# A change to a kernel

A Trainium2 kernel in raw Bass. Each change is traced through the code before it is run; then its result is given, and at the end why.

## The inputs

From the reference program:

~~~python
kernel_name = 'mk_seq_postln_d1_jaxref_r4_906d6c'
~~~

The reference program's inputs, by name, type and shape:

~~~text
L0_attn_x: float32 [8, 512, 256]
L0_attn_W_in: float32 [256, 768]
L0_attn_b_in: float32 [768]
L0_attn_short_w: float32 [768, 3]
L0_attn_short_b: float32 [768]
L0_attn_W1: float32 [3, 64]
L0_attn_b1: float32 [64]
L0_attn_f1: float32 [64]
L0_attn_W2: float32 [64, 64]
L0_attn_b2: float32 [64]
L0_attn_f2: float32 [64]
L0_attn_W3: float32 [64, 256]
L0_attn_b3: float32 [256]
L0_attn_filter_bias: float32 [256]
L0_attn_W_out: float32 [256, 256]
L0_attn_b_out: float32 [256]
L0_ffn_gate_w: float32 [16, 256]
L0_ffn_w1: float32 [16, 128, 256]
L0_ffn_w3: float32 [16, 128, 256]
L0_ffn_w2: float32 [16, 256, 128]
L0_ffn_sw1: float32 [128, 256]
L0_ffn_sw3: float32 [128, 256]
L0_ffn_sw2: float32 [256, 128]
~~~

## The kernel

This version passes the check below. Parts that the changes do not touch are left out, as marked.

~~~python
from contextlib import ExitStack
import numpy as np
import concourse.bass as bass
from concourse import mybir
F32 = mybir.dt.float32
F32R = mybir.dt.float32r
I32 = mybir.dt.int32
U32 = mybir.dt.uint32
ALU = mybir.AluOpType
ACT = mybir.ActivationFunctionType
AXX = mybir.AxisListType.X
P = 128
B, L, D = 8, 512, 256
TT = L // P
DC = D // P
UC = 3 * DC
NF = L // 2 // P
HF = 64
E, TOPK, HID = 16, 4, 128
PARTS = TOPK + 1
NTOK = B * L
ROW = D + 2
UNROLL = 8
# ... lines 24 to 34 stand in the diff
GTILE.append(NTILE - GTILE[0])
# ... lines 36 to 42 stand in the diff
LOW = 1024
NPAD = (E + SPARE) * P
EPS = 1e-5
# ... lines 46 to 48 left out
def shape_constants():
# ... lines 50 to 66 left out
    step = np.where(np.arange(SEG) % E == E - 1, 1 - E, 1)
# ... lines 68 to 89 left out
def build(nc, io, out):
    ctx = ExitStack()
    with ctx:
        def sb(name, shape, dt=F32):
            return ctx.enter_context(nc.sbuf_tensor(name, shape, dt))
        def sem(name):
            return ctx.enter_context(nc.semaphore(name))
        rows_d = nc.dram_tensor("expert_rows", [NROWS, ROW], F32, kind="Internal").ap()
        parts_d = nc.dram_tensor("token_parts", [NTOK * PARTS + NPAD, D], F32, kind="Internal").ap()
# ... lines 99 to 102 left out
        w13_hi = sb("w13_hi", [P, W13], F32R)
# ... lines 104 to 106 left out
        bout = sb("bout", [P, D])
        ident = sb("ident", [P, P])
# ... lines 109 to 111 left out
        base0 = sb("base0", [P, E])
# ... lines 113 to 119 left out
        xtok = sb("xtok", [P, TT, D])
        r = sb("r", [P, TT, D])
        stats = sb("stats", [P, TT, 6])
        var = sb("var", [P, TT])
        mdiff = sb("mdiff", [P, TT])
        msum = sb("msum", [P, TT])
        sd = sb("sd", [P, TT])
        rstd = sb("rstd", [P, TT])
        nmr = sb("nmr", [P, TT])
        mhalf = sb("mhalf", [P, TT])
        x1 = [sb(f"x1_{q}", [P, TT, D]) for q in range(2)]
# ... lines 131 to 133 left out
        lg = sb("lg", [P, TT, E])
# ... lines 135 to 139 left out
        onehot = sb("onehot", [P, TT, TOPK, E])
        maskp = sb("maskp", [P, 2 * TT + 1, E])
        base = sb("base", [P, E])
        slot_e = sb("slot_e", [P, TT, E])
        slot_f = sb("slot_f", [P, TT * TOPK])
        slot = [sb(f"slot{q}", [P, TT * TOPK], U32) for q in range(2)]
        aT = sb("aT", [P, L])
        acc = sb("acc", [P, TT, D])
# ... lines 148 to 151 left out
        h1T = early[0:HF, 3 * L:4 * L]
        h2T = early[0:HF + 1, 4 * L:5 * L]
        fw1 = early[0:3, 5 * L:5 * L + HF]
# ... lines 155 to 170 stand in the diff
            def ab_(name, shape, dt=F32):
                return half.enter_context(nc.sbuf_tensor(name, shape, dt))
            def as_read(name, shape):
                with nc.sbuf_tensor(name, shape, F32) as place:
# ... lines 175 to 183 left out
            even = ab_("even", [P, NF, 2 * D])
# ... lines 185 to 198 left out
        goes = sb("goes", [P, RING], I32)
        ty = sb("ty", [P, UNROLL, D])
# ... lines 201 to 205 left out
        taT_lo = sb("taT_lo", [P, 2, 2, P], F32R)
        row_last = sb("row_last", [P, TT, TOPK, ROW])
        later = row_last[:, :, :, :].rearrange("p t k r -> p (t k r)")
# ... lines 209 to 215 stand in the diff
                             "ld_ffn", "ld_moe", "ld_route", "ld_dump"))
        ld_xT, ld_xhi, pool_xlo = sem("ld_xT"), sem("ld_xhi"), sem("pool_xlo")
        first_hi, first_lo = sem("first_hi"), sem("first_lo")
        ld_xtok = sem("ld_xtok")
        ln_bn, ln_mv, ln_var, ln_sd, ln_rstd, ln_nmr = (
            sem(n) for n in ("ln_bn", "ln_mv", "ln_var", "ln_sd", "ln_rstd", "ln_nmr"))
        k_mm, k_arg, k_sin, k_filt, k_fwd, k_even, k_sum, zeroed = (
            sem(n) for n in ("k_mm", "k_arg", "k_sin", "k_filt", "k_fwd", "k_even", "k_sum", "zeroed"))
        pe_u, pe_fwd, pe_y, pe_x1T, pe_gate, pe_h, pe_zT, pe_o, pe_sh, pe_rank = (
            sem(n) for n in ("pe_u", "pe_fwd", "pe_y", "pe_x1T", "pe_gate", "pe_h", "pe_zT", "pe_o",
                             "pe_sh", "pe_rank"))
        act_u, act_s, act_even, act_x1T, act_exp, act_silu, act_zT, act_x1, act_row = (
            sem(n) for n in ("act_u", "act_s", "act_even", "act_x1T", "act_exp", "act_silu", "act_zT", "act_x1", "act_row"))
# ... lines 229 to 231 left out
        pool_xb, pool_conv, pool_seen, dve_seen = (sem(n) for n in ("pool_xb", "pool_conv", "pool_seen", "dve_seen"))
        act_tap = sem("act_tap")
        scattered = sem("scattered")
        stored = [sem(f"stored{q}") for q in range(2)]
        cut_made, tabled, padded, tab_made, tab_ready = sem("cut_made"), sem("tabled"), sem("padded"), sem("tab_made"), sem("tab_ready")
        ld_xt = [sem(f"ld_xt{q}") for q in range(RING)]
        t_xT, t_h, t_aT, t_y = (sem(n) for n in ("t_xT", "t_h", "t_aT", "t_y"))
        t_xhi, t_xlo, t_sl, t_a, t_ahi, t_alo, t_yc, t_goes = (
            sem(n) for n in ("t_xhi", "t_xlo", "t_sl", "t_a", "t_ahi", "t_alo", "t_yc", "t_goes"))
        ld_w13 = [sem(f"ld_w13_{n}") for n in range(NPART)]
        ld_w2, lo_made = sem("ld_w2"), sem("lo_made")
# ... lines 243 to 248 stand in the diff
        ZEROED = 8 + UC
        BATCH_ROWS = 16 * TT * TOPK
        ORDER = [4, 5, 2, 3, 0, 1]
        VC = 2 * DC
# ... lines 253 to 258 stand in the diff
                body(i, i % 2, i // 2)
            with eng.Fori((first + 1) // 2, (end + 1) // 2) as h:
                body(2 * h - 1, 1, h - 1)
                body(2 * h, 0, h)
            for i in range(end, B + 1):
# ... lines 264 to 279 stand in the diff
            return isinstance(i, int) and i == 1
        def has_next(i):
            return not (isinstance(i, int) and i >= B - 1)
        def two_next(i):
            return not (isinstance(i, int) and i >= B - 2)
        def is_end(i):
            return isinstance(i, int) and i == B - 1
        def has_this(i):
            return not (isinstance(i, int) and i == B)
        def x1_bank(i, c):
# ... lines 290 to 296 stand in the diff
                    if b:
                        last(*b, 2 * j)
                        last(*b, 2 * j + 1)
            for g in range(first):
                group(g, g % 2, g // 2)
                if between:
                    between(g)
            with eng.Fori(first // 2, (NSUM if last else NTURN) // 2) as h:
                group(2 * h, 0, h)
                group(2 * h + 1, 1, h)
            if last:
                half = NSUM // 2
                group(NSUM, 0, half, 0, 0, 0)
                group(NSUM + 1, 1, half, 1, 1, 0)
                with eng.Fori(1, LAST_B // 2) as h:
                    group(2 * h + NSUM, 0, h + half, 2 * h, 0, h)
                    group(2 * h + NSUM + 1, 1, h + half, 2 * h + 1, 1, h)
            for j in range(AT_Y):
# ... lines 315 to 323 stand in the diff
                g, j, q, h = g - n, j - d + n * PAIRS, (q - n) % 2, h + (q - n) // 2 if (q - n) // 2 else h
            else:
                j = j - d
            if isinstance(g, int) and not 0 <= g < NTURN:
# ... lines 328 to 330 left out
        def _(sp):
            for dst, name in ((pe, "c_pe"), (fw1, "W1"), (fpar[:, :], "fpar")):
                sp.dma_start(dst, io[name]).then_inc(ld_net, 16)
# ... lines 334 to 354 left out
            def table_row(g):
                sp.wait_ge(tab_made, g + 1)
                for n, (tab, at) in enumerate(((tab_row, 0), (tab_e, 2 * AT_Y))):
                    at += g * GTILE[0]
                    sp.dma_start(tab[0:1, at:at + GTILE[g]], tab_col[g][0:GTILE[g], n:n + 1]).then_inc(tab_ready, 16)
            def pad(e, at):
                sp.dma_start(rows_d[bass.ds(at, P), :].bitcast(I32), io["c_pad"][e * P:(e + 1) * P, :]).then_inc(padded, 16)
            def body(i, q, h):
                if two_next(i):
# ... lines 364 to 370 stand in the diff
                    k = E // NPART
                    for n in range(NPART):
                        sp.dma_start(w13_lo[:, n * PART:(n + 1) * PART].bitcast(F32).rearrange("p (e c n) -> p e c n", e=k, c=DC),
# ... lines 374 to 378 left out
                    table_row(0)
                if has_next(i):
                    sp.wait_ge(dve_r, 2 * (i + 1))
                    sp.dma_start(xtok[:, :, :], io["x"][i + 1].rearrange("(t p) d -> p t d", p=P)
# ... lines 383 to 390 left out
            def turn(g, j, q, h, *b):
                if not back(g, j, q, h, 0):
                    return
                if j == 0:
# ... lines 395 to 399 left out
                    first_row[:] = load_several(sp, tab_row[0:1, bass.ds(g * UNROLL, UNROLL)], UNROLL,
                                                f"row{len(calls)}", NROWS - P)
                after(sp, t_a, 2 * (g * PAIRS + j + 1) - RING)
                for u in (2 * j, 2 * j + 1):
                    sp.dma_start(xt[:, q * UNROLL + u, :], rows_d[bass.ds(first_row[u], P), :]).then_inc(ld_xt[q * UNROLL + u], 16)
                if isinstance(g, int) and 3 <= g < 3 + SPREAD:
                    pad_one(g, j)
            def pad_one(g, j):
                n = UNROLL
                if j == 0:
                    calls.append(g)
                    pad_at[:] = load_several(sp, pad_row[0:1, (g - 3) * n:(g - 2) * n], n, f"pad{len(calls)}", NROWS - P)
# ... lines 412 to 427 stand in the diff
                    if not is0(b):
                        sp.wait_ge(ln_bn, TT * (B + b - 1) + t + 1)
# ... lines 430 to 441 stand in the diff
            def round_x(i):
                after(pool, pe_u, UC * i)
                pool.dma_start(xT_hi[:, :, :], io["xT"][i].rearrange("(c p) t -> p c t", p=P)).then_inc(ld_xhi, 16)
            def rest_x(i):
                pool.wait_ge(ld_xT, 16 * (i + 1))
                pool.wait_ge(ld_xhi, 16 * i)
                nc.gpsimd.tensor_tensor(out=xT_lo[:, :, :], in0=xT[:, :, :], in1=xT_hi[:, :, :].bitcast(F32),
                                        op=ALU.subtract).then_inc(pool_xlo, 1)
            def add_bias(i):
                pool.wait_ge(ld_xtok, 16 * (i + 1))
                nc.gpsimd.tensor_tensor(out=xtok[:, :, :], in0=xtok[:, :, :],
                                        in1=bout[:, :].unsqueeze(1).broadcast_to([P, TT, D]),
                                        op=ALU.add).then_inc(pool_xb, 1)
            def conv_x0(i, q):
                for c in range(DC):
                    dst = x0[q][:, c, :]
# ... lines 458 to 491 left out
            def scatter(n, q, src):
                pool.indirect_dma_start(
                    out=rows_d, out_offset=bass.IndirectOffsetOnAxis(ap=slot[q][:, n:n + 1], axis=0),
                    in_=src[:, n // TOPK, n % TOPK, :], in_offset=None).then_inc(scattered, 16)
            batches(pool, body, 3, B - 3)
            def turn(g, j, q, h, *b):
                pair = back(g, j, q, h, AT_Y)
                if pair:
# ... lines 500 to 503 left out
                    for u in (2 * v, 2 * v + 1):
                        pool.indirect_dma_start(
                            out=parts_d,
# ... lines 507 to 519 stand in the diff
            def forward(f, src, done, i=0):
                for s in range(2):
                    if f == 1 and s == 1:
                        after(pe_e, dve_slot, SLOT_N * (i - 1))
                    ps = bank[SUMS[f][s]]
                    for part in range(2):
                        for t in range(2):
                            mm = te_.matmul(ps[:, part * D:(part + 1) * D],
                                            fwd[:, 2 * s + t, part * NF * P + f * P:part * NF * P + (f + 1) * P],
                                            src[:, 2 * s + t, :], start=(t == 0), stop=(t == 1))
                    mm.then_inc(done, 1)
            def project_u(i, pieces=range(UC)):
                for n in pieces:
# ... lines 533 to 542 left out
                    for c in range(DC):
                        for part, (w, x) in enumerate(((w_in_hi, xT_hi), (w_in_lo, xT_hi), (w_in_hi, xT_lo))):
                            mm = te_.matmul(bank[n % 2][:, :], w[:, c, m * P:(m + 1) * P], x[:, c, :],
                                            start=(c == 0 and part == 0), stop=(c == DC - 1 and part == 2))
                    mm.then_inc(pe_u, 1)
            def transpose_z(i):
# ... lines 549 to 552 left out
                for t in range(TT):
                    at = t // 2 + (t % 2) * 2 * P
                    for c in range(DC):
                        mm = te_.transpose(bank[6 + t // 2][:, (t % 2) * D + c * P:(t % 2) * D + (c + 1) * P],
# ... lines 557 to 559 left out
            def project_out(i):
                pe_e.wait_ge(dve_y, DC * (i + 1))
                for t in range(TT):
                    for c in range(DC):
                        mm = te_.matmul(bank[4 + t // 2][:, (t % 2) * D:(t % 2 + 1) * D],
# ... lines 565 to 578 left out
            for t in range(TT):
                at = t // 2 + (t % 2) * 2 * P
                mm = te_.matmul(bank[2 + t // 2][:, (t % 2) * D:(t % 2 + 1) * D], h2T[:, at:at + 2 * P - 1:2],
# ... lines 582 to 678 left out
            def ranks(i, to):
# ... lines 680 to 682 left out
                for s in range(TT + 1):
                    at = TT - s
                    mm = te_.matmul(bank[to][:, 0:(TT + 1) * E], (ones if s else tri)[:, :],
# ... lines 686 to 702 left out
            def turn(g, j, q, h, *b):
# ... lines 704 to 706 left out
                if pair:
# ... lines 708 to 713 left out
                    for a in range(2):
                        mm = te_.transpose(bank[4 + v % 2][:, a * P:(a + 1) * P], ta[:, v % 2, a, :], ident[:, :])
                    mm.then_inc(t_aT, 1)
                pair = back(g, j, q, h, AT_H)
                if pair:
# ... lines 719 to 723 left out
                    for a in range(2):
                        e = expert[2 * (j - AT_H + AT_Y) + a]
                        for c in range(DC):
                            at = bass.ds(e * (DC * 2 * HID) + c * 2 * HID, 2 * HID)
                            mm = products((w13_hi[:, at], w13_lo[:, at]),
# ... lines 729 to 735 left out
                if pair:
                    for a in range(2):
                        at = q * UNROLL + 2 * j + a
                        pe_e.wait_ge(ld_xt[at], 16 * (h + 1))
                        for c in range(DC):
                            mm = te_.transpose(bank[j % 2][:, (a * DC + c) * P:(a * DC + c + 1) * P], xt[:, at, c * P:(c + 1) * P],
# ... lines 742 to 744 left out
                if pair:
                    _, v, _, _, k = pair
                    if isinstance(k, int) and k == 0:
                        pe_e.wait_ge(dve_acc, 2 * B)
                    pe_e.wait_ge(t_alo, k + 1)
                    for a in range(2):
                        at = bass.ds(expert[2 * j + a] * D, D)
                        mm = products((w2_hi[:, at], w2_lo[:, at]), (taT_hi[:, v % 2, a, :], taT_lo[:, v % 2, a, :]),
                                      bank[6 + v % 2][:, a * D:(a + 1) * D], True, True)
                    mm.then_inc(t_y, 1)
            def second_table(g):
                if g == 2:
                    pe_e.wait_ge(tab_ready, 64)
            def sum_one(b, t):
# ... lines 759 to 773 stand in the diff
            sc.dma_start(w_in[:, :, :], io["W_in"].rearrange("(c p) n -> p c n", p=P)).then_inc(ld_win, 16)
            sc.dma_start(chan[:, :], io["chan"]).then_inc(ld_chan, 16)
            act.wait_ge(zeroed, ZEROED)
            sc.activation(sd[:, :], mhalf[:, :], ACT.Sin).then_inc(first_hi, 1)
            act.wait_ge(ld_win, 16)
            for c in range(DC):
                sc.copy(w_in_hi[:, c, :], w_in[:, c, :]).then_inc(first_hi, 1)
            act.wait_ge(ld_xT, 16)
            sc.copy(xT_hi[:, :, :], xT[:, :, :]).then_inc(first_hi, 1)
# ... lines 783 to 786 left out
            def short_conv(i, q):
                def first_tap(n):
# ... lines 789 to 796 left out
                    dst = (x0[q], x1c, vc)[m // DC][:, m % DC, :]
                    sc.activation(dst, up[n][:, 0:L], ACT.Identity, bias=s_b[:, m:m + 1],
                                  scale=tap(0, m)).then_inc(act_s, 1)
# ... lines 800 to 820 left out
            def store_acc(i, q):
                act.wait_ge(dve_acc, 2 * (i + 1))
                sc.dma_start(parts_d[bass.ds(i * L * PARTS, L * PARTS), :].rearrange("(t p k) d -> p t k d", p=P, k=PARTS)[:, :, TOPK, :],
                             acc[:, :, :]).then_inc(stored[q], 16)
# ... lines 825 to 894 left out
            def turn(g, j, q, h, *b):
# ... lines 896 to 909 left out
                if pair:
                    g_, v, _, _, k = pair
                    act.wait_ge(t_xT, k + 1)
                    sc.copy(xtT_hi[:, v % 2, :, :, :].rearrange("p a c t -> p (a c t)"), bank[v % 2][:, :]).then_inc(t_xhi, 1)
                    for u in (2 * v, 2 * v + 1):
                        after(act, res_out[u], 16 * (g_ - 1))
                    at = q * UNROLL + 2 * v
                    sc.copy(goes[:, at:at + 2], xt[:, at:at + 2, D + 1].bitcast(I32)).then_inc(t_goes, 1)
                pair = back(g, j, q, h, AT_Y)
                if pair:
                    g_, v, _, _, k = pair
                    act.wait_ge(t_y, k + 1)
                    for u in (2 * v, 2 * v + 1):
                        after(act, res_out[u], 16 * g_)
                    sc.copy(ty[:, 2 * v:2 * v + 2, :].rearrange("p a d -> p (a d)"), bank[6 + v % 2][:, :]).then_inc(t_yc, 1)
# ... lines 925 to 953 stand in the diff
            ve.memset(ones[:, :], 1.0).then_inc(zeroed, 1)
            for q in range(UC):
                ve.memset(up[q][:, 0:2], 0.0).then_inc(zeroed, 1)
            ve.memset(h2T[HF:HF + 1, :], 1.0).then_inc(zeroed, 1)
            ve.memset(cuts[:, :, :], 0.0).then_inc(zeroed, 1)
            ve.memset(edge[:, :, :], 0.0).then_inc(zeroed, 1)
            ve.memset(mhalf[:, :], -0.5).then_inc(zeroed, 1)
# ... lines 961 to 977 left out
            def conv(i, n):
                m = ORDER[n]
                dst = (None, x1c, vc)[m // DC][:, m % DC, :]
# ... lines 981 to 988 left out
            def fold(n, f, src, copied, dst, done):
                dve.wait_ge(src, 2 * (NF * n + f + 1))
                dve.wait_ge(copied, NF * n + f + 1)
                odd = bank[SUMS[f][1]][:, :]
# ... lines 993 to 996 left out
            def norm_var(n):
                even, odd = stats[:, :, 0:3], stats[:, :, 3:6]
                dve.wait_ge(ln_bn, TT * (n + 1))
                ve.tensor_tensor(mdiff[:, :], even[:, :, 1], odd[:, :, 1], ALU.subtract).then_inc(ln_mv, 1)
                ve.tensor_tensor(msum[:, :], even[:, :, 1], odd[:, :, 1], ALU.add).then_inc(ln_mv, 1)
                ve.tensor_tensor(var[:, :], even[:, :, 2], odd[:, :, 2], ALU.add).then_inc(ln_mv, 1)
                dve.wait_ge(ln_mv, 5 * n + 1)
                ve.tensor_tensor(mdiff[:, :], mdiff[:, :], mdiff[:, :], ALU.mult).then_inc(ln_mv, 1)
                dve.wait_ge(ln_mv, 5 * n + 3)
                ve.tensor_scalar(var[:, :], var[:, :], 1.0 / D, EPS, ALU.mult, ALU.add).then_inc(ln_mv, 1)
                dve.wait_ge(ln_mv, 5 * (n + 1))
                ve.scalar_tensor_tensor(var[:, :], mdiff[:, :], 0.25, var[:, :], ALU.mult, ALU.add).then_inc(ln_var, 1)
# ... lines 1009 to 1061 left out
            def body(i, q, h):
# ... lines 1063 to 1073 left out
                if has_this(i):
                    after(dve, pe_o, 2 * i)
                    for c in range(DC):
                        dve.wait_ge(pe_y, DC * i + c + 1)
                        dve.wait_ge(pool_conv, 2 * DC * (i + 1))
                        ve.scalar_tensor_tensor(yx[:, c, :].rearrange("p (m s) -> p m s", s=2),
                                                bank[4 + c][:, :].rearrange("p (s m) -> p m s", s=2), f_bias[:, c:c + 1],
                                                x0[q][:, c, :].rearrange("p (m s) -> p m s", s=2),
                                                ALU.add, ALU.mult).then_inc(dve_y, 1)
                if is_end(i):
                    slots(i, q, h, 6)
# ... lines 1085 to 1091 stand in the diff
                    low13(1)
                    return
                if not has_this(i):
# ... lines 1095 to 1120 left out
            def low13(n):
                if n % (PART // LOW) == 0:
                    dve.wait_ge(ld_w13[n // (PART // LOW)], 16)
                at = slice(n * LOW, (n + 1) * LOW)
                ve.tensor_tensor(w13_lo[:, at], w13_lo[:, at].bitcast(F32), w13_hi[:, at].bitcast(F32),
                                 ALU.subtract).then_inc(lo_made, 1)
            def low2(n):
                if n == 0:
                    dve.wait_ge(ld_w2, 16)
                at = slice(n * LOW, (n + 1) * LOW)
# ... lines 1131 to 1168 left out
            def slots(i, q, h, at):
# ... lines 1170 to 1172 left out
                ve.tensor_tensor(slot_e[:, :, :], rank[:, 0:TT, :], base[:, :].unsqueeze(1).broadcast_to([P, TT, E]),
                                 ALU.add).then_inc(dve_slot, 1)
                dve.wait_ge(dve_slot, n0 + 1)
                ve.tensor_tensor(base[:, :], base[:, :], rank[:, TT, :], ALU.add).then_inc(dve_slot, 1)
                ve.tensor_tensor(onehot[:, :, :, :], onehot[:, :, :, :],
                                 slot_e[:, :, :].unsqueeze(2).broadcast_to([P, TT, TOPK, E]), ALU.mult).then_inc(dve_slot, 1)
                dve.wait_ge(dve_slot, n0 + 3)
                ve.tensor_reduce(out=slot_f[:, :], in_=onehot[:, :, :, :].rearrange("p t k e -> p (t k) e"),
                                 axis=AXX, op=ALU.add).then_inc(dve_slot, 1)
                dve.wait_ge(dve_slot, n0 + 4)
                ve.tensor_copy(slot[1 - q][:, :], slot_f[:, :]).then_inc(dve_slot, 1)
                if not isinstance(i, int) and q == 0:
# ... lines 1185 to 1191 stand in the diff
                for a in range(2):
                    dve.wait_ge(pe_o, 2 * i + a + 1)
                    ve.tensor_tensor(r[:, 2 * a:2 * a + 2, :].rearrange("p t d -> p (t d)"), bank[4 + a][:, :],
                                     xtok[:, 2 * a:2 * a + 2, :].rearrange("p t d -> p (t d)"), ALU.add).then_inc(dve_r, 1)
# ... lines 1196 to 1198 left out
                norm_var(i)
            def end_rows(i):
                if row_of(i) is row:
                    after(dve, scattered, BATCH_ROWS * i)
                ve.tensor_tensor(row_of(i)[:, :, :, D], m8[:, :, 0:TOPK], rden[:, :].unsqueeze(2).broadcast_to([P, TT, TOPK]),
                                 ALU.mult).then_inc(dve_row, 1)
                ve.tensor_copy(row_of(i)[:, :, :, D + 1].bitcast(I32), dest[:, :].rearrange("p (t k) -> p t k", k=TOPK)
                               ).then_inc(dve_row, 1)
                dve.wait_ge(dve_row, 3 * i + 2)
                ve.tensor_scalar(dest[:, :], dest[:, :], L * PARTS, None, ALU.add).then_inc(dve_row, 1)
            def table(g, parts=range(4)):
                for part in parts:
                    steps = [TAB_AT[g][part]]
                    def step(ins):
                        steps[0] += 1
                        ins.then_inc(tabled, 1)
                        dve.wait_ge(tabled, steps[0])
# ... lines 1216 to 1243 stand in the diff
                        ve.sem_inc(tab_made, 1)
            batches(dve, body)
            def turn(g, j, q, h, *b):
                if isinstance(g, int) and g == 1:
                    table(1, (j,))
                pair = back(g, j, q, h, AT_A)
                if pair:
                    _, v, _, _, k = pair
                    dve.wait_ge(t_ahi, k + 1)
                    ve.tensor_tensor(taT_lo[:, v % 2, :, :].rearrange("p a t -> p (a t)"), bank[4 + v % 2][:, 0:2 * P],
                                     taT_hi[:, v % 2, :, :].rearrange("p a t -> p (a t)").bitcast(F32), ALU.subtract
                                     ).then_inc(t_alo, 1)
                pair = back(g, j, q, h, AT_H)
                if pair:
                    _, v, q_, _, k = pair
                    dve.wait_ge(t_sl, k + 1)
                    for a in range(2):
                        ve.scalar_tensor_tensor(ta[:, v % 2, a, :], bank[2 + v % 2][:, (2 * a + 1) * HID:(2 * a + 2) * HID],
                                                xt[:, q_ * UNROLL + 2 * v + a, D:D + 1], tsl[:, v % 2, a, :],
                                                ALU.mult, ALU.mult).then_inc(t_a, 1)
                pair = back(g, j, q, h, 0)
                if pair:
                    _, v, _, _, k = pair
                    dve.wait_ge(t_xhi, k + 1)
                    ve.tensor_tensor(xtT_lo[:, v % 2, :, :, :].rearrange("p a c t -> p (a c t)"), bank[v % 2][:, :],
                                     xtT_hi[:, v % 2, :, :, :].rearrange("p a c t -> p (a c t)").bitcast(F32), ALU.subtract
                                     ).then_inc(t_xlo, 1)
            def sum_parts(b, q, t):
# ... lines 1272 to 1312 stand in the diff
    a = {k.replace("L0_", ""): np.asarray(v) for k, v in inputs.items()}
    def cols(v):
        return v.reshape(-1, P).T
# ... lines 1316 to 1343 left out
~~~

## The check

Each version is built for the chip and then run in the instruction-level simulator with its race detector on. The run must end, and the outputs must be finite and agree with the reference within bounds. A version can fail by a data race, a semaphore race, a deadlock, NaN or inf, wrong values, a read of memory that it has not written, or a refusal by the build. The simulator fills memory that was never written with NaN and refuses most reads of bytes that still belong to an earlier tile.

## Change 1, to the kernel above

~~~diff
--- before.py
+++ after.py
@@ -24,11 +24,12 @@
 AT_H, AT_A, AT_Y = 2, 4, 5
 PAIRS = UNROLL // 2
 RING = 2 * UNROLL
-CUTS = (B // 2, B - 2)
+CUTS = (B // 2, B - 2, B - 1)
+NCLASS = len(CUTS) + 2
 def most_tiles(batches):
     return -(-((batches * L * TOPK + E * (P - 1)) // P) // UNROLL) * UNROLL
 NTILE = most_tiles(B)
-NTURN, NTURN0, NTURN1 = NTILE // UNROLL, most_tiles(CUTS[0]) // UNROLL, most_tiles(CUTS[1]) // UNROLL
+NTURN, NTURN0, NTURN2 = NTILE // UNROLL, most_tiles(CUTS[0]) // UNROLL, most_tiles(CUTS[2]) // UNROLL
 NSUM = NTURN - CUTS[1]
 TFULL = (CUTS[0] * L * TOPK - E * (P - 1)) // P // UNROLL
 GTILE = [CUTS[1] * L * TOPK // P // UNROLL * UNROLL]
@@ -36,7 +37,7 @@
 SPARE = NTILE - B * L * TOPK // P
 REGION = B * L + P
 NROWS = E * REGION + SPARE * P
-SEG = 4 * E
+SEG = NCLASS * E
 W13, W2 = E * DC * 2 * HID, E * D
 NPART = 4
 PART = W13 // NPART
@@ -155,16 +156,17 @@
         fw2 = early[0:HF, 5 * L + HF:5 * L + 2 * HF]
         fw3 = early[0:HF + 1, 5 * L + 2 * HF:5 * L + 2 * HF + D]
         decay, filt = x1
-        cuts = sb("cuts", [P, 4, E])
-        edge = sb("edge", [P, 5, E])
-        cnt = onehot[:, 0, :, :]
-        cend = onehot[:, 1, :, :].rearrange("p k e -> p (k e)")
-        past = onehot[:, 2:4, :, :].rearrange("p a k e -> p a (k e)")
-        cnt_i = slot_e[:, :, :].bitcast(I32)
-        move = lg[:, :, :]
-        tab_f = slot_f[:, 0:2]
+        cuts = sb("cuts", [P, NCLASS, E])
+        edge = sb("edge", [P, NCLASS + 1, E])
+        temp = xtok[:, :, :].rearrange("p t d -> p (t d)")
+        cnt = temp[:, 0:SEG].rearrange("p (k e) -> p k e", e=E)
+        cend = temp[:, SEG:2 * SEG]
+        past = temp[:, 2 * SEG:4 * SEG].rearrange("p (a n) -> p a n", a=2)
+        move = temp[:, 4 * SEG:5 * SEG]
+        cnt_i = temp[:, 5 * SEG:6 * SEG].rearrange("p (k e) -> p k e", e=E).bitcast(I32)
+        tab_f = temp[:, 6 * SEG:6 * SEG + 2]
         tab_col = [sb(f"tab_col{g}", [P, 2], I32) for g in range(2)]
-        tab_row = sb("tab_row", [1, NTILE], I32)
+        tab_row = bout[0:1, 0:NTILE].bitcast(I32)
         tab_e = sb("tab_e", [1, 2 * AT_Y + NTILE + 2 * UNROLL], I32)
         pad_row = sb("pad_row", [1, E], I32)
         with ExitStack() as half:
@@ -209,7 +211,8 @@
         ob = [later[:, 0:TT * D].rearrange("p (t d) -> p t d", d=D), xtok[:, :, :]]
         more_parts = later[:, TT * D:(TT + PARTS) * D]
         yb = [early[:, t * PARTS * D:(t + 1) * PARTS * D] for t in range(TT - 1)] + [more_parts]
-        s1 = [r, acc]
+        s1 = [r, x1[0]]
+        yb_end = [w13_hi[:, t * TOPK * D:(t + 1) * TOPK * D].bitcast(F32) for t in range(TT)]
         bank = [ctx.enter_context(nc.psum_tensor(f"bank{q}", [P, 512], F32)) for q in range(8)]
         ld_net, ld_net2, ld_decay, ld_ident, ld_win, ld_chan, ld_fwd, ld_inv, ld_out, ld_ffn, ld_moe, ld_route, ld_dump = (
             sem(n) for n in ("ld_net", "ld_net2", "ld_decay", "ld_ident", "ld_win", "ld_chan", "ld_fwd", "ld_inv", "ld_out",
@@ -243,6 +246,7 @@
         res_out = [sem(f"res_out{u}") for u in range(UNROLL)]
         ld_last = [sem(f"ld_last{t}") for t in range(TT)]
         f_add, f_root, f_ob, end_stored = (sem(n) for n in ("f_add", "f_root", "f_ob", "end_stored"))
+        end_mv, end_var, end_root, end_nmr = (sem(n) for n in ("end_mv", "end_var", "end_root", "end_nmr"))
         pe_sum, act_sum = sem("pe_sum"), sem("act_sum")
         ARG_N, TOP_N, SLOT_N = 7, 2 * TT + 4, 5
         TAB_AT = ((0, 3, 7, 11), (17, 22, 26, 30))
@@ -253,6 +257,9 @@
         SUMS = ((2, 3), (7, 6))
         SPREAD = E // UNROLL
         LAST_B = CUTS[1]
+        END_B = B - 1
+        ACC_STORED = (B // 2, B // 2 - 1)
+        END_HALF = TT // 2
         block = ctx.enter_context(nc.Block())
         def batches(eng, body, first=3, end=B - 1):
             for i in range(first):
@@ -264,16 +271,20 @@
                 body(i, i % 2, i // 2)
         def in_tail(b):
             return isinstance(b, int) and b >= LAST_B
+        def is_last(b):
+            return isinstance(b, int) and b == END_B
         def on_pe(b, t):
-            return t == 1 or (t == 3 and in_tail(b))
+            return t == TT - 1 if is_last(b) else t == 1 or (t == 3 and in_tail(b))
         def pe_sums(b, t):
-            return LAST_B + 2 * (b - LAST_B) + (t + 1) // 2 if in_tail(b) else b + 1
+            if is_last(b):
+                return LAST_B + 3
+            return LAST_B + (t + 1) // 2 if in_tail(b) else b + 1
         def dve_adds(b, t):
+            if is_last(b):
+                return 9 * LAST_B + 6 + 3 * t
             if in_tail(b):
-                return 9 * LAST_B + 6 * (b - LAST_B) + 3 * (t // 2)
+                return 9 * LAST_B + 3 * (t // 2)
             return 9 * b + 3 * (0, 0, 1, 2)[t]
-        def at_end(b):
-            return isinstance(b, int) and b == B
         def is0(i):
             return isinstance(i, int) and i == 0
         def is1(i):
@@ -290,7 +301,7 @@
             return c if is_end(i) else 6 + c
         def row_of(i):
             return row_last if isinstance(i, int) and i == B - 1 else row
-        def tiles(eng, turn, first, between=None, last=None):
+        def tiles(eng, turn, first, between=None, last=None, end=None):
             def group(g, q, h, *b):
                 for j in range(PAIRS):
                     turn(g, j, q, h, *b)
@@ -315,9 +326,9 @@
                 g = NTURN + j // PAIRS
                 turn(g, j % PAIRS, g % 2, g // 2)
             if last:
-                for b in range(LAST_B, B + 1):
-                    for u in range(UNROLL):
-                        last(b, b % 2, b // 2, u)
+                for u in range(UNROLL):
+                    last(LAST_B, LAST_B % 2, LAST_B // 2, u)
+                end()
         def back(g, j, q, h, d):
             n = (d - j + PAIRS - 1) // PAIRS
             if n > 0:
@@ -364,7 +375,7 @@
                     load_xT(i + 2)
                 if isinstance(i, int) and i == 2:
                     sp.dma_start(rows_d[E * REGION:, :].bitcast(I32), io["c_pad"][E * P:, :]).then_inc(ld_dump, 16)
-                if isinstance(i, int) and i == CUTS[1] + 1:
+                if isinstance(i, int) and i == LAST_B + 1:
                     sp.wait_ge(dve_conv, 2 * VC * B)
                     sp.wait_ge(pool_conv, 2 * DC * B)
                     sp.wait_ge(pe_u, UC * B)
@@ -412,16 +423,16 @@
                 for u in (2 * j, 2 * j + 1):
                     pad((g - 3) * n + u, pad_at[u])
             def last(b, q, h, u):
-                if u == UNROLL - 1 and has_this(b):
+                if u == UNROLL - 1:
                     load_parts(b, q)
             def load_parts(b, q):
                 if is0(b):
-                    sp.wait_ge(stored[0], 16 * (B // 2))
-                    sp.wait_ge(stored[1], 16 * (B // 2))
-                if in_tail(b) and b == LAST_B:
+                    for n in range(2):
+                        sp.wait_ge(stored[n], 16 * ACC_STORED[n])
+                if in_tail(b):
                     for n in range(UNROLL):
-                        sp.wait_ge(res_out[n], 16 * NTURN)
-                elif not in_tail(b) and q == 0:
+                        sp.wait_ge(res_out[n], 16 * NTURN2)
+                elif q == 0:
                     for n in range(UNROLL):
                         sp.wait_ge(res_out[n], 16 * (b + NTURN0))
                 for t in range(TT):
@@ -430,12 +441,21 @@
                     sp.dma_start(yb[t],
                                  parts_d[bass.ds((b * L + t * P) * PARTS, P * PARTS), :].rearrange("(p k) d -> p (k d)", k=PARTS)
                                  ).then_inc(ld_last[t], 16)
-            tiles(sp, turn, 8, lambda g: g == 2 and table_row(1), last)
-            sp.wait_ge(f_ob, TT - TT // 2)
-            sp.dma_start(out[B - 1, L // 2:, :].rearrange("(t p) d -> p t d", p=P), ob[(B - 1) % 2][:, TT // 2:, :]
-                         ).then_inc(end_stored, 16)
-            for q in range(2):
-                sp.wait_ge(stored[q], 16 * B)
+            def end():
+                for n in range(UNROLL):
+                    sp.wait_ge(res_out[n], 16 * NTURN)
+                for t in range(TT):
+                    at = (END_B * L + t * P) * PARTS
+                    sp.dma_start(yb_end[t].rearrange("p (k d) -> p k d", k=TOPK),
+                                 parts_d[at:at + P * PARTS, :].rearrange("(p k) d -> p k d", k=PARTS)[:, 0:TOPK, :]
+                                 ).then_inc(ld_last[t], 16)
+                sp.wait_ge(f_ob, 1)
+                sp.wait_ge(act_x1, TT * 2 * B - 1)
+                sp.dma_start(out[END_B, L // 2:, :].rearrange("(t p) d -> p t d", p=P), ob[END_B % 2][:, END_HALF:, :]
+                             ).then_inc(end_stored, 16)
+            tiles(sp, turn, 8, lambda g: g == 2 and table_row(1), last, end)
+            sp.wait_ge(stored[0], 16 * (ACC_STORED[0] + B // 2))
+            sp.wait_ge(stored[1], 16 * (ACC_STORED[1] + B // 2))
             sp.wait_ge(end_stored, 16)
         @block.gpsimd
         def _(pool):
@@ -507,13 +527,21 @@
                             out_offset=bass.IndirectOffsetOnAxis(ap=goes[:, q_ * UNROLL + u:q_ * UNROLL + u + 1].bitcast(U32), axis=0),
                             in_=ty[:, u, :], in_offset=None
                         ).then_inc(res_out[u], 16)
+            def root(b):
+                pool.wait_ge(ln_var, B + b + 1)
+                pool.wait_ge(act_x1, TT * (B + b))
+                nc.gpsimd.tensor_tensor(out=rstd[:, :], in0=var[:, :], in1=mhalf[:, :], op=ALU.pow).then_inc(f_root, 1)
             def last(b, q, h, u):
-                if is0(b) or u != (0 if isinstance(b, int) and in_tail(b - 1) else 1):
-                    return
-                pool.wait_ge(ln_var, B + b)
-                pool.wait_ge(act_x1, TT * (B + b - 1))
-                nc.gpsimd.tensor_tensor(out=rstd[:, :], in0=var[:, :], in1=mhalf[:, :], op=ALU.pow).then_inc(f_root, 1)
-            tiles(pool, turn, 2, None, last)
+                if not is0(b) and u == 1:
+                    root(b - 1)
+            def end():
+                root(LAST_B)
+                pool.wait_ge(act_x1, TT * (B + END_B))
+                for half in range(2):
+                    at = slice(half * END_HALF, (half + 1) * END_HALF)
+                    pool.wait_ge(end_var, half + 1)
+                    nc.gpsimd.tensor_tensor(out=rstd[:, at], in0=var[:, at], in1=mhalf[:, at], op=ALU.pow).then_inc(end_root, 1)
+            tiles(pool, turn, 2, None, last, end)
         @block.tensor
         def _(pe_e):
             te_ = nc.tensor
@@ -759,15 +787,19 @@
                 pe_e.wait_ge(ld_last[t], 16 * (b + 1))
                 if not is0(b) and not (t == 3 and b == LAST_B):
                     pe_e.wait_ge(act_sum, pe_sums(b - 1, t))
+                part = [yb[t][:, k * D:(k + 1) * D] for k in range(PARTS)]
+                if is_last(b):
+                    part = [yb_end[t][:, k * D:(k + 1) * D] for k in range(TOPK)] + [acc[:, t, :]]
                 for k in range(PARTS):
-                    mm = te_.matmul(bank[4 + t // 2][:, 0:D], ident[:, :], yb[t][:, k * D:(k + 1) * D],
-                                    start=(k == 0), stop=(k == PARTS - 1))
+                    mm = te_.matmul(bank[4 + t // 2][:, 0:D], ident[:, :], part[k], start=(k == 0), stop=(k == PARTS - 1))
                 mm.then_inc(pe_sum, 1)
                 summed[:] = [pe_sums(b, t)]
             def last(b, q, h, u):
-                if in_tail(b) and has_this(b) and u % 2 == 0 and on_pe(b, u // 2):
+                if in_tail(b) and u % 2 == 0 and on_pe(b, u // 2):
                     sum_one(b, u // 2)
-            tiles(pe_e, turn, 4, second_table, last)
+            def end():
+                sum_one(END_B, TT - 1)
+            tiles(pe_e, turn, 4, second_table, last, end)
         @block.scalar
         def _(act):
             sc = nc.scalar
@@ -925,29 +957,43 @@
             def copy_sum(b, q, t):
                 act.wait_ge(pe_sum, pe_sums(b, t))
                 sc.copy(s1[q][:, t, :], bank[4 + t // 2][:, 0:D]).then_inc(act_sum, 1)
+            def finish(b, q, h, half):
+                if half == 0:
+                    act.wait_ge(ln_nmr, B + b + 1)
+                    act.wait_ge(stored[q], 16 * (ACC_STORED[q] + h))
+                for t in range(half * END_HALF, (half + 1) * END_HALF):
+                    sc.activation(ob[q][:, t, :], s1[q][:, t, :], ACT.Identity, bias=nmr[:, t:t + 1],
+                                  scale=rstd[:, t:t + 1]).then_inc(act_x1, 1)
+            def store(b, q):
+                act.wait_ge(act_x1, TT * (B + b + 1))
+                sc.dma_start(out[bass.ds(b, 1)].rearrange("o (t p) d -> p (o t) d", p=P), ob[q]).then_inc(stored[q], 16)
             def last(b, q, h, u):
                 t = u // 2
-                if in_tail(b) and has_this(b) and u % 2 and on_pe(b, t):
+                if in_tail(b) and u % 2 and on_pe(b, t):
                     copy_sum(b, q, t)
-                if is0(b):
-                    return
-                n = (1, 1, 2) if isinstance(b, int) and in_tail(b - 1) else (4, 5, 6)
-                if u == n[0]:
-                    act.wait_ge(ln_nmr, B + b)
-                    act.wait_ge(stored[1 - q], 16 * (B // 2 + (h if q else h - 1)))
+                if not is0(b):
+                    if u in (4, 5):
+                        finish(b - 1, 1 - q, h if q else h - 1, u - 4)
+                    if u == 6:
+                        store(b - 1, 1 - q)
+            def end():
+                q, t = END_B % 2, TT - 1
                 for half in range(2):
-                    if u == n[half] and not (at_end(b) and half):
-                        for t in range(2 * half, 2 * half + 2):
-                            sc.activation(ob[1 - q][:, t, :], s1[1 - q][:, t, :], ACT.Identity, bias=nmr[:, t:t + 1],
-                                          scale=rstd[:, t:t + 1]).then_inc(act_x1, 1)
-                if u == n[2] and at_end(b):
-                    act.wait_ge(act_x1, TT * 2 * B - TT // 2)
-                    sc.dma_start(out[b - 1, 0:L // 2, :].rearrange("(t p) d -> p t d", p=P), ob[1 - q][:, 0:TT // 2, :]
-                                 ).then_inc(stored[1 - q], 16)
-                elif u == n[2]:
-                    act.wait_ge(act_x1, TT * (B + b))
-                    sc.dma_start(out[bass.ds(b - 1, 1)].rearrange("o (t p) d -> p (o t) d", p=P), ob[1 - q]).then_inc(stored[1 - q], 16)
-            tiles(act, turn, 2, lambda g: g == 0 and store_acc(B - 1, (B - 1) % 2), last)
+                    finish(LAST_B, 1 - q, LAST_B // 2, half)
+                store(LAST_B, 1 - q)
+                copy_sum(END_B, q, t)
+                act.wait_ge(stored[q], 16 * (ACC_STORED[q] + END_B // 2))
+                act.wait_ge(end_nmr, 1)
+                for n in range(END_HALF):
+                    sc.activation(ob[q][:, n, :], s1[q][:, n, :], ACT.Identity, bias=nmr[:, n:n + 1],
+                                  scale=rstd[:, n:n + 1]).then_inc(act_x1, 1)
+                act.wait_ge(act_x1, TT * (B + END_B) + END_HALF)
+                sc.dma_start(out[END_B, 0:L // 2, :].rearrange("(t p) d -> p t d", p=P), ob[q][:, 0:END_HALF, :]
+                             ).then_inc(stored[q], 16)
+                act.wait_ge(end_nmr, 2)
+                sc.activation(ob[q][:, t, :], s1[q][:, t, :], ACT.Identity, bias=nmr[:, t:t + 1],
+                              scale=rstd[:, t:t + 1]).then_inc(act_x1, 1)
+            tiles(act, turn, 2, None, last, end)
         @block.vector
         def _(dve):
             ve = nc.vector
@@ -1085,7 +1131,7 @@
                     residual(i)
                     end_rows(i - 1)
                     norm_scales(i)
-                    dve.wait_ge(cut_made, 4)
+                    dve.wait_ge(cut_made, 5)
                     table(0)
                     dve.wait_ge(ld_moe, 32)
                     low13(0)
@@ -1185,7 +1231,9 @@
                     ve.tensor_copy(cuts[:, 0:2, :], cuts[:, 2:3, :].broadcast_to([P, 2, E])).then_inc(cut_made, 1)
                     dve.wait_ge(cut_made, 2 * h - 3)
                     dve.wait_ge(dve_slot, n0 + 2)
-                    ve.tensor_copy(cuts[:, 2:4, :], base[:, :].unsqueeze(1).broadcast_to([P, 2, E])).then_inc(cut_made, 1)
+                    ve.tensor_copy(cuts[:, 2:, :], base[:, :].unsqueeze(1).broadcast_to([P, NCLASS - 2, E])).then_inc(cut_made, 1)
+                if is_end(i):
+                    ve.tensor_copy(cuts[:, 3:, :], base[:, :].unsqueeze(1).broadcast_to([P, NCLASS - 3, E])).then_inc(cut_made, 1)
             def residual(i):
                 after(dve, act_x1, TT * i)
                 dve.wait_ge(pool_xb, i + 1)
@@ -1216,28 +1264,28 @@
                     if part == 0:
                         if g:
                             step(ve.tensor_copy(pad_row[:, :], base[0:1, :]))
-                            step(ve.tensor_copy(cuts[:, 3, :], base[:, :]))
+                            step(ve.tensor_copy(cuts[:, NCLASS - 1, :], base[:, :]))
                         step(ve.tensor_tensor(cnt[:, 0, :], cuts[:, 0, :], base0[:, :], ALU.subtract))
-                        step(ve.scalar_tensor_tensor(cnt[:, 1:4, :], cuts[:, 1:4, :], float(P - 1),
-                                                     base0[:, :].unsqueeze(1).broadcast_to([P, 3, E]), ALU.add, ALU.subtract))
+                        step(ve.scalar_tensor_tensor(cnt[:, 1:, :], cuts[:, 1:, :], float(P - 1),
+                                                     base0[:, :].unsqueeze(1).broadcast_to([P, NCLASS - 1, E]),
+                                                     ALU.add, ALU.subtract))
                         step(ve.tensor_copy(cnt_i, cnt))
                     if part == 1:
                         step(ve.tensor_scalar(cnt_i, cnt_i, P.bit_length() - 1, None, ALU.arith_shift_right))
-                        step(ve.tensor_copy(edge[:, 1:5, :], cnt_i))
-                        step(ve.tensor_tensor(cnt, edge[:, 1:5, :], edge[:, 0:4, :], ALU.subtract))
+                        step(ve.tensor_copy(edge[:, 1:, :], cnt_i))
+                        step(ve.tensor_tensor(cnt, edge[:, 1:, :], edge[:, 0:NCLASS, :], ALU.subtract))
                         step(ve.tensor_tensor_scan(cend, ones[:, 0:SEG], cnt.rearrange("p k e -> p (k e)"), 0.0, ALU.mult, ALU.add))
                     if part == 2:
-                        step(ve.tensor_tensor(cnt, edge[:, 1:5, :], cend.rearrange("p (k e) -> p k e", e=E), ALU.subtract))
-                        step(ve.scalar_tensor_tensor(cnt, cnt, float(P), base0[:, :].unsqueeze(1).broadcast_to([P, 4, E]),
+                        step(ve.tensor_tensor(cnt, edge[:, 1:, :], cend.rearrange("p (k e) -> p k e", e=E), ALU.subtract))
+                        step(ve.scalar_tensor_tensor(cnt, cnt, float(P), base0[:, :].unsqueeze(1).broadcast_to([P, NCLASS, E]),
                                                      ALU.mult, ALU.add))
-                        val, mv = cnt.rearrange("p k e -> p (k e)"), move.rearrange("p t e -> p (t e)")
+                        val, mv = cnt.rearrange("p k e -> p (k e)"), move
                         step(ve.tensor_tensor(mv[:, 0:SEG - 1], val[:, 1:SEG], val[:, 0:SEG - 1], ALU.subtract))
-                        step(ve.tensor_scalar(mv[:, SEG - 1:SEG], edge[:, 4, E - 1:E], float(-P), float(REGION), ALU.mult, ALU.add))
+                        step(ve.tensor_scalar(mv[:, SEG - 1:SEG], edge[:, NCLASS, E - 1:E], float(-P), float(REGION), ALU.mult, ALU.add))
                     if part == 3:
-                        mv = move.rearrange("p t e -> p (t e)")
                         step(ve.tensor_scalar(past[:, 0, :], cend, tile_at[:, g:g + 1], None, ALU.is_le))
                         step(ve.tensor_tensor(past[:, 1, :], past[:, 0, :], tile_at[:, 4:4 + SEG], ALU.mult))
-                        step(ve.tensor_tensor(past[:, 0, :], past[:, 0, :], mv, ALU.mult))
+                        step(ve.tensor_tensor(past[:, 0, :], past[:, 0, :], move, ALU.mult))
                         step(ve.tensor_reduce(out=tab_f, in_=past, axis=AXX, op=ALU.add))
                         step(ve.tensor_scalar(tab_col[g][:, 0:1], tab_f[:, 0:1], tile_at[:, 2 + g:3 + g], None, ALU.add))
                         step(ve.tensor_copy(tab_col[g][:, 1:2], tab_f[:, 1:2]))
@@ -1272,41 +1320,64 @@
                 dve.wait_ge(ld_last[t], 16 * (b + 1))
                 dve.wait_ge(act_x1, TT * (B + b - 1))
                 n = dve_adds(b, t)
-                dst, part = s1[q][:, t, :], [yb[t][:, k * D:(k + 1) * D] for k in range(PARTS)]
-                ve.tensor_tensor(yb[t][:, 0:2 * D], yb[t][:, 0:2 * D], yb[t][:, 2 * D:4 * D], ALU.add).then_inc(f_add, 1)
+                dst, src = s1[q][:, t, :], yb_end[t] if is_last(b) else yb[t]
+                fifth = acc[:, t, :] if is_last(b) else src[:, TOPK * D:PARTS * D]
+                ve.tensor_tensor(src[:, 0:2 * D], src[:, 0:2 * D], src[:, 2 * D:4 * D], ALU.add).then_inc(f_add, 1)
                 dve.wait_ge(f_add, n + 1)
-                ve.tensor_tensor(dst, part[0], part[1], ALU.add).then_inc(f_add, 1)
+                ve.tensor_tensor(dst, src[:, 0:D], src[:, D:2 * D], ALU.add).then_inc(f_add, 1)
                 dve.wait_ge(f_add, n + 2)
-                ve.tensor_tensor(dst, dst, part[4], ALU.add).then_inc(f_add, 1)
+                ve.tensor_tensor(dst, dst, fifth, ALU.add).then_inc(f_add, 1)
                 dve.wait_ge(f_add, n + 3)
                 norm_stats(s1[q], t)
             def pe_stats(b, q, t):
                 dve.wait_ge(act_sum, pe_sums(b, t))
                 norm_stats(s1[q], t)
             def norm_end(b):
-                dve.wait_ge(f_root, b)
+                dve.wait_ge(f_root, b + 1)
                 ve.scalar_tensor_tensor(nmr[:, :], msum[:, :], -0.5, rstd[:, :], ALU.mult, ALU.mult).then_inc(ln_nmr, 1)
+            def half_var(half):
+                at, n = slice(half * END_HALF, (half + 1) * END_HALF), 5 * half
+                even, odd = stats[:, at, 0:3], stats[:, at, 3:6]
+                dve.wait_ge(ln_bn, TT * (B + END_B) + (half + 1) * END_HALF)
+                ve.tensor_tensor(mdiff[:, at], even[:, :, 1], odd[:, :, 1], ALU.subtract).then_inc(end_mv, 1)
+                ve.tensor_tensor(msum[:, at], even[:, :, 1], odd[:, :, 1], ALU.add).then_inc(end_mv, 1)
+                ve.tensor_tensor(var[:, at], even[:, :, 2], odd[:, :, 2], ALU.add).then_inc(end_mv, 1)
+                dve.wait_ge(end_mv, n + 1)
+                ve.tensor_tensor(mdiff[:, at], mdiff[:, at], mdiff[:, at], ALU.mult).then_inc(end_mv, 1)
+                dve.wait_ge(end_mv, n + 3)
+                ve.tensor_scalar(var[:, at], var[:, at], 1.0 / D, EPS, ALU.mult, ALU.add).then_inc(end_mv, 1)
+                dve.wait_ge(end_mv, n + 5)
+                ve.scalar_tensor_tensor(var[:, at], mdiff[:, at], 0.25, var[:, at], ALU.mult, ALU.add).then_inc(end_var, 1)
+            def half_end(half):
+                at = slice(half * END_HALF, (half + 1) * END_HALF)
+                dve.wait_ge(end_root, half + 1)
+                ve.scalar_tensor_tensor(nmr[:, at], msum[:, at], -0.5, rstd[:, at], ALU.mult, ALU.mult).then_inc(end_nmr, 1)
             def last(b, q, h, u):
-                tail = isinstance(b, int) and in_tail(b - 1)
                 if not is0(b) and u == 0:
                     norm_var(B + b - 1)
-                if not is0(b) and u == (0 if at_end(b) else 1 if tail else 2):
-                    norm_end(b)
-                if u == 0 and at_end(b):
-                    dve.wait_ge(ln_nmr, 2 * B)
-                    dve.wait_ge(stored[1 - q], 16 * (B // 2 + h - 1))
-                    for t in range(TT // 2, TT):
-                        ve.tensor_scalar(ob[1 - q][:, t, :], s1[1 - q][:, t, :], rstd[:, t:t + 1], nmr[:, t:t + 1],
-                                         ALU.mult, ALU.add).then_inc(f_ob, 1)
-                if not has_this(b):
-                    return
+                if not is0(b) and u == 2:
+                    norm_end(b - 1)
                 if u == 4:
                     pe_stats(b, q, 1)
                 if u % 2 == 0 and not on_pe(b, u // 2):
                     sum_parts(b, q, u // 2)
                 if u == 7 and on_pe(b, 3):
                     pe_stats(b, q, 3)
-            tiles(dve, turn, 2, None, last)
+            def end():
+                q, t = END_B % 2, END_HALF
+                norm_var(B + LAST_B)
+                norm_end(LAST_B)
+                sum_parts(END_B, q, 0)
+                sum_parts(END_B, q, 1)
+                half_var(0)
+                sum_parts(END_B, q, 2)
+                half_end(0)
+                pe_stats(END_B, q, 3)
+                half_var(1)
+                half_end(1)
+                dve.wait_ge(end_nmr, 2)
+                ve.tensor_scalar(ob[q][:, t, :], s1[q][:, t, :], rstd[:, t:t + 1], nmr[:, t:t + 1], ALU.mult, ALU.add).then_inc(f_ob, 1)
+            tiles(dve, turn, 2, None, last, end)
 def kernel(**inputs):
     import concourse.bacc as bacc
     from concourse.bass_utils import run_bass_kernel_spmd
~~~

### Trace

Step 1, hunks in order.
- CUTS becomes (4, 6, 7), NCLASS 5, NTURN2 replaces NTURN1, SEG goes from 64 to 80.
- `cuts` and `edge` grow. The table scratch moves into `xtok`, and `tab_row` into row 0 of `bout`.
- `s1[1]` becomes `x1[0]`. `yb_end` lies on `w13_hi`.
- Semaphores end_mv, end_var, end_root and end_nmr are new, as are END_B, ACC_STORED and END_HALF.
- `is_last` is new, and `on_pe`, `pe_sums`, `dve_adds` are renumbered. `tiles` gets `end`, run after `last(6, ...)`.
- SP: stored counts, res_out counts, an `end` that loads batch 7 into `yb_end`, final waits.
- Pool: `root`, and half-wise roots. PE: `part` from `yb_end` and `acc`.
- ACT: `finish`, `store`, `end`; the store of `acc` for batch 7 is dropped.
- DVE: cut_made 5, five-class table, `half_var`, `half_end`, `end`.

Step 2, constants. NTILE = ceil(18416/128) = 144, so NTURN = 18. NTURN0 = 10. most_tiles(7) = 128, so NTURN2 = 16. NSUM = 12. Groups 12 to 17 sum batches 0 to 5; batch 6 is summed by `last` after the tail and batch 7 by `end`.

Step 3, do the cuts hold the right bases? The loop trips at i = 4 and i = 6 make four copies: cuts 0 and 1 hold the base after 4 batches, cuts 2: the base after 6. At i = 7 the new copy puts the base after 7 into 3:, as slots(7) ranks batch 6. That is increment five, and `dve.wait_ge(cut_made, 5)` is met. In table(1) `cuts[:, NCLASS - 1, :]` takes the final base. Table 0 covers 96 tiles, and classes 0 to 2 already hold at least 12288/128 = 96, so the unfinished classes cannot alter it.

Step 4, does the scratch fit and is `xtok` free? It uses 6*80+2 = 482 of 1024 columns; `ones[:, 0:SEG]` uses 80. table(0) follows residual(7), the last printed reader of `xtok`, on the same queue and behind norm_var's wait for `ln_bn`, and there is no load of x[8]. table(1) runs in turn 1, long before ob[1] is written in group 14. `tile_at` is declared in a left out line; its width is not judged.

Step 5, `tab_row` in `bout`: 144 of 256 columns. Its DMA waits for tab_made, after residual(7), which waited for pool_xb 8, the last bias add. That closes on `dve.wait_ge(pool_xb, i + 1)`.

Step 6, `s1[1] = x1[0]`. The last batch in x1[0] is 6, and the turns' first y product waits for dve_acc 2*B, so it is dead by group 13. `acc` then keeps batch 7 intact as the fifth part, with token t*128+p at acc[p, t], the layout of the former store.

Step 7, `yb_end` on `w13_hi`: 4096 of 8192 columns. SP waits for res_out 16*18, behind t_yc, t_y and the PE products, so the weights are no longer read.

Step 8, stored counts. Acc stores: 4 on stored[0], 3 on stored[1]. Out stores: 4 each. The final waits 16*8 and 16*7 match. finish(6) waits for 16*(4+3), which is outs 0, 2 and 4. ACT in `end` waits for 16*(3+3), outs 1, 3 and 5. Counts agree.

Step 9, the sum counters. pe_sums: batch 5 gives 6, batch 6 gives 7 and 8, batch 7 gives 9. dve_adds: batch 6 has 54 and 57, batch 7 has 60, 63, 66. half_var(0) waits for ln_bn 62, reached after two tiles of batch 7. f_root 7 precedes norm_end(6). No cycle appears.

Step 10, is the statistics storage of batch 7 ordered against finish(6)? finish(6) reads rstd and nmr on ACT. Pool waits for act_x1 60 before writing rstd; half_end(0) waits for end_root 1 behind it. Both writes are covered.

Step 11, who guards ob[1]? store(5, 1), issued by ACT at `last(6, u=6)`, reads all of ob[1] by DMA and increments stored[1] to 96. Two writers follow. ACT has `act.wait_ge(stored[q], 16 * (ACC_STORED[q] + END_B // 2))`. DVE ends with `ve.tensor_scalar(ob[q][:, t, :], s1[q][:, t, :], ...)` for q = 1, t = 2, preceded only by `dve.wait_ge(end_nmr, 2)`. The removed block had `dve.wait_ge(stored[1 - q], 16 * (B // 2 + h - 1))`; nothing replaces it.

Step 12, can another wait carry that order to DVE?
- end_nmr is DVE's own.
- end_root 2 comes from Pool, whose latest ACT value is act_x1 60. That is reached by finish(6), after store(5) was issued but before ACT waits for stored[1].
- act_sum 9 comes from copy_sum(7, 3), which ACT runs just before its stored[1] wait.
- sum_parts asks act_x1 56.
- ld_last comes from SP, whose stored waits cover acc stores before batch 0 and the kernel end only.
None depends on stored[1] = 96. A DMA that was issued need not have finished reading; the page "DMA: Bandwidth & Descriptors" in the Trainium skill gives the full completion increment as evidence, and DVE waits for none here. The DMA's read of ob[1][:, 2, :] and the DVE write are unordered.

Step 13, the batch 7 load's semaphore. Before each earlier reload `sp.wait_ge(ln_bn, ...)` proves the previous ld_last[t] was consumed. In `end` SP waits only for res_out, so loads 6 and 7 can both be in flight on ld_last[t], and the waits for 112 can be met by a mix of increments. The same page warns of two DMAs in flight sharing one semaphore. This is a second weakness; it bites only if the sixth load is still moving when turn 18's scatters are done.

Step 14, remaining place: SP's out store waits for f_ob 1 and act_x1 63, which is the DVE tile and ACT's third tile; ACT's half store waits for 62. Both match.

Step 15, weighing. Step 12 leaves an unordered pair on every schedule, as no chain of waits exists. Step 13 is a possible semaphore race that depends on overlap and on how same-queue loads are counted. The forecast is a data race on ob[1], with the semaphore race as the runner-up.

Verdict before the run: it fails with a data race (chance of passing: 15 in 100).

### Result

The version failed with a semaphore race.

~~~text
SemaphoreRace: SP (I-1155) increments semaphore 221:ld_last0 from 112 to 128 and is not ordered after DVE (I-9280)'s wait for it >= 112, which can be met by SP (I-1140) (incremented it to 112) and also by this update: on hardware the wait may pass after either.
~~~

## Trying a fix

Step 13 found this: the increment of `ld_last0` to 128 is batch 7's load in SP's `end`, and DVE's wait for 112 is batch 6's. SP must wait for batch 6's `ln_bn`, tile by tile, before reloading. The slip of steps 11 and 12, DVE's missing `stored[1]` wait, is mended too.

~~~diff
--- before.py
+++ after.py
@@ -446,4 +446,5 @@
                     sp.wait_ge(res_out[n], 16 * NTURN)
                 for t in range(TT):
+                    sp.wait_ge(ln_bn, TT * (B + END_B - 1) + t + 1)
                     at = (END_B * L + t * P) * PARTS
                     sp.dma_start(yb_end[t].rearrange("p (k d) -> p k d", k=TOPK),
@@ -1377,4 +1378,5 @@
                 half_end(1)
                 dve.wait_ge(end_nmr, 2)
+                dve.wait_ge(stored[q], 16 * (ACC_STORED[q] + END_B // 2))
                 ve.tensor_scalar(ob[q][:, t, :], s1[q][:, t, :], rstd[:, t:t + 1], nmr[:, t:t + 1], ALU.mult, ALU.add).then_inc(f_ob, 1)
             tiles(dve, turn, 2, None, last, end)
~~~

`ln_bn` 57 to 60 follow batch 6's statistics in tile order, and PE's wait is covered through `act_sum`. Batch 6 needs nothing from SP's `end`, so no cycle arises. DVE now waits for `stored[1]` 96; ACT's increment to 112 follows its own wait for 96, so it does not race. The remaining risk is a hidden fault in left-out lines, such as the width of `tile_at` or early users of the reused tiles. Chance of passing: 80 in 100.

The patched version passed the check.

The run confirms that with both waits the version passes the simulator's check; it was not run on a chip. The `ln_bn` wait cures the reported fault and gives up some overlap: the batch 7 load of each tile, though it goes to a separate place, cannot start before batch 6's statistics of that tile. That is more order than the rule needs: by the rule below, a wait in SP's `end` for `ld_last[t]` at 112 would be enough for the semaphore. That variant was not run. The `stored[1]` wait was not run alone, so the run does not prove that the check needs it.

## Why change 1 failed

The message names an increment that the wait did not count and that is not ordered after the wait. Such an increment is safe when it is ordered after the wait, or after the increments that the wait counted; the batch 7 load was ordered after neither. Before the change batch 7 went through `load_parts`, whose `sp.wait_ge(ln_bn, TT * (B + b - 1) + t + 1)` held each reload; `res_out` in `end()` follows Pool's scatters, which depend on no batch 6 sum.

A chip could be harmed: the page "DMA: Bandwidth & Descriptors" of the Trainium skill says that with two DMAs in flight on one semaphore, early completions of the later one can fill the count while the earlier data is still stale. How often this would happen was not run.

The trace in hindsight. Step 13 found the cause, but step 15 ranked it second as "a possible semaphore race that depends on overlap and on how same-queue loads are counted". It assumed that timing decides. The missing order is as certain as the one in step 12. Program position was a further clue: SP issues the batch 7 load before `sp.wait_ge(f_ob, 1)`, whereas the write that step 11 blames is the last instruction in DVE's `end`, the one that increments `f_ob`. Step 13 also calls the earlier load the sixth; batch 6 is the seventh.

The data race on `ob[1]` in steps 11 and 12 stands by the printed code, though no run shown reports it. The patched version lacks it, since DVE waits for the completed store of batch 5.

To carry over. When a change adds a load that increments a semaphore used by earlier loads, check that the new load is ordered after every consumer's wait on the previous count, or after the completion of the loads that those waits counted; if neither holds, expect the check to report a semaphore race, whatever the timing.
